# A change to a kernel

A Trainium2 kernel in raw Bass. Each change is traced through the code before it is run; then its result is given, and at the end why.

## The inputs

From the reference program:

~~~python
kernel_name = 'mk_flamingo_gated_d1_seqx_r2_c6c78f'
~~~

The reference program's inputs, by name, type and shape:

~~~text
x: float32 [8, 512, 512]
ctx_1024: float32 [8, 512, 512]
g_xattn: float32 [1]
g_ffn: float32 [1]
L0_xattn_Wq: float32 [512, 512]
L0_xattn_Wk: float32 [512, 512]
L0_xattn_Wv: float32 [512, 512]
L0_xattn_Wo: float32 [512, 512]
L0_xattn_bo: float32 [512]
L0_ffn_gate_w: float32 [512, 8]
L0_ffn_Wu: float32 [8, 512, 128]
L0_ffn_Wv: float32 [8, 512, 128]
L0_ffn_Wo: float32 [8, 128, 512]
~~~

## The kernel

This version passes the check below. Parts that the changes do not touch are left out, as marked.

~~~python
import concourse.bass as bass
from concourse import mybir
from contextlib import ExitStack
F32 = mybir.dt.float32
F16 = mybir.dt.float16
I32 = mybir.dt.int32
U32 = mybir.dt.uint32
ALU = mybir.AluOpType
ACT = mybir.ActivationFunctionType
AXX = mybir.AxisListType.X
P = 128
XS = 16.0
# ... lines 13 to 15 left out
NEWTON = 3
LN_CHAIN = 7 + 2 * NEWTON
class Count:
    def __init__(self, value=0):
        self.set(value, value)
    def set(self, value, parity):
        self.value, self.parity = value, parity
    def take(self, n=1):
        now, self.bank = self.value, self.parity % 2
        self.value, self.parity = now + n, self.parity + n
        return now
def since(eng, sem, count):
    if not isinstance(count, int) or count > 0:
        eng.wait_ge(sem, count)
def layernorm_factors(nc, link, x, stats, work, wi, rs, nb, k):
    v, hv, a, y, d, s, m2 = (work[:, k, n:n + 1] for n in range(7))
    n = x.shape[-1]
    link(nc.vector.bn_stats(stats[:, k, :], x))
    even, odd = (stats[:, k, 1:2], stats[:, k, 2:3]), (stats[:, k, 4:5], stats[:, k, 5:6])
    nc.vector.tensor_tensor(d, even[0], odd[0], ALU.subtract)
    nc.vector.tensor_tensor(s, even[0], odd[0], ALU.add)
    link(nc.vector.scalar_tensor_tensor(out=m2, in0=even[1], scalar=n * EPS, in1=odd[1], op0=ALU.add, op1=ALU.add))
    link(nc.vector.scalar_tensor_tensor(out=a, in0=d, scalar=0.25, in1=d, op0=ALU.mult, op1=ALU.mult))
    link(nc.vector.scalar_tensor_tensor(out=v, in0=m2, scalar=1.0 / n, in1=a, op0=ALU.mult, op1=ALU.add))
    nc.vector.tensor_scalar(hv, v, 0.5, None, ALU.mult)
    link(nc.vector.tensor_scalar(wi[:, k, 0:1].bitcast(U32), v.bitcast(U32), 1, None, ALU.logical_shift_right))
    link(nc.vector.tensor_scalar(y.bitcast(I32), wi[:, k, 0:1], -1.0, RSQRT_SEED, ALU.mult, ALU.add))
    for _ in range(NEWTON):
        link(nc.vector.scalar_tensor_tensor(out=a, in0=y, scalar=hv, in1=y, op0=ALU.mult, op1=ALU.mult))
        link(nc.vector.scalar_tensor_tensor(out=y, in0=a, scalar=-1.5, in1=y, op0=ALU.add, op1=ALU.mult))
    link(nc.vector.tensor_scalar(rs, y, XS * (-1.0) ** NEWTON, None, ALU.mult))
    return nc.vector.scalar_tensor_tensor(out=nb, in0=s, scalar=-0.5, in1=rs, op0=ALU.mult, op1=ALU.mult)
def attention_phase(nc, x, ctx_in, g1, wq, wk, wv, wo, bo, x2_dram, ident):
    B, S, D = x.shape
    HD = 64
    KC = D // P
    TT = S // P
    PAIRS = D // P
    HB = 2 * PAIRS
    SC2 = XS * XS
    SHIFT = 44.0
    QS = 1.0 / WS
# ... lines 58 to 65 stand in the diff
        sb = lambda name, shape, dt=F32: ctx.enter_context(nc.sbuf_tensor(name, shape, dt))
        ps = lambda name, shape, dt=F32: ctx.enter_context(nc.psum_tensor(name, shape, dt))
        sem = lambda name: ctx.enter_context(nc.semaphore(name))
        W = {n: (sb(f"w{n}_hi", [P, KC, D], F16), sb(f"w{n}_lo", [P, KC, D], F16)) for n in "qkvo"}
        x_in = sb("x_in", [P, TT, D])
        c_in = sb("c_in", [P, TT, D])
        xn = sb("xn", [P, 2, D])
        xT = [(sb(f"xT_hi{r}", [P, KC, S], F16), sb(f"xT_lo{r}", [P, KC, S], F16)) for r in range(2)]
        cT = [(sb(f"cT_hi{r}", [P, KC, S], F16), sb(f"cT_lo{r}", [P, KC, S], F16)) for r in range(2)]
        native = {n: (sb(f"{n}_hi", [P, S], F16), sb(f"{n}_lo", [P, S], F16)) for n in "qk"}
        K1, K2, Q1, Q2 = (sb(n, [P, 4, 2, S], F16) for n in ("K1", "K2", "Q1", "Q2"))
        V = sb("V", [P, 2, TT, HB, 2 * HD + 1], F16)
        P32 = sb("P32", [P, TT, S])
        Ph = sb("Ph", [P, 2, TT, S], F16)
        Pl = sb("Pl", [P, 2, TT, S], F16)
        O = [sb(f"O{r}", [P, TT, D]) for r in range(2)]
        oT = (sb("oT_hi", [P, KC, P], F16), sb("oT_lo", [P, KC, P], F16))
        xr = sb("xr", [P, 2, D])
        xb = sb("xb", [P, 2, D])
        x2t = sb("x2t", [P, 2, D])
# ... lines 86 to 96 stand in the diff
        rec = sb("rec", [P, 2, TT])
        ST = ps("ST", [P, 2, S])
        MX = ps("MX", [P, 2, S])
        PV = ps("PV", [P, 2, 4, P])
        G = ps("G", [P, 2, S])
        stage = {"q": P32, "k": O[0], "v": O[1], "o": P32}
        w_ld = {n: sem(f"w{n}_loaded") for n in "qkvo"}
        w_hi = sem("weight_hi_done")
        w_ready = sem("weights_ready")
        const_ld = sem("constants_loaded")
        tanh_done = sem("gate_tanh_done")
# ... lines 108 to 113 stand in the diff
        ln_ready = sem("ln_factors_ready")
        xn_ready = sem("xn_ready")
        chain = sem("vector_chain")
        filled = sem("general_bank_filled")
        hi_done = sem("hi_part_written")
        evacuated = sem("general_bank_evacuated")
        qk_dma = [sem(f"qk_arranged{s}") for s in range(4)]
        m_dma = [sem(f"max_rows_placed{s}") for s in range(4)]
        mx_filled = sem("max_scores_filled")
        mx_taken = sem("row_max_taken")
        mneg_ready = sem("negated_max_ready")
        st_filled = sem("scores_filled")
        p_ready = sem("probs_f32_ready")
        ph_ready = sem("probs_hi_ready")
        pl_vec = sem("probs_lo_first_half")
        pl_pool = sem("probs_lo_second_half")
# ... lines 130 to 134 left out
        def at_batch(unit, b):
            unit.set(b * BATCH_UNITS + (PRE_UNITS - 8), PRE_UNITS - 8)
        def slot_and_use(b, j):
            return j % 4, b + j // 4 + 1
        def batches(eng, unit, step):
            for j in range(4):
                step(0, j)
            with eng.Fori(0, (B - 4) // 2) as i:
# ... lines 143 to 147 left out
            for b in range(B - 3, B):
# ... lines 149 to 151 left out
        block = ctx.enter_context(nc.Block())
        @block.sync
        def _(sp):
            for r in range(2):
                sp.sem_inc(x2_st[r], 16)
            def load_tile(b, t):
                sp.dma_start(x_in[:, t, :], xt[b, t]).then_inc(x_ld[t], 16)
                sp.dma_start(c_in[:, t, :], ct[b, t]).then_inc(c_ld[t], 16)
            def arrange(b, j, uq):
                s, use = slot_and_use(b, j)
                for n, (one, two) in (("q", (Q1, Q2)), ("k", (K1, K2))):
                    sp.wait_ge(evacuated, uq + 1 + (n == "k"))
                    hi, lo = native[n]
                    E, Od = slice(0, HD), slice(HD, P)
                    moves = [(one, E, 0, hi, E), (one, Od, 0, hi if n == "q" else lo, E),
                             (one, Od, 1, hi, Od), (one, E, 1, hi if n == "q" else lo, Od),
# ... lines 168 to 176 stand in the diff
            for t in range(TT):
                load_tile(0, t)
                if t == 0:
                    sp.dma_start(stage["q"][:], wq.rearrange("(c p) n -> p c n", p=P)).then_inc(w_ld["q"], 16)
                    sp.dma_start(stage["k"][:], wk.rearrange("(c p) n -> p c n", p=P)).then_inc(w_ld["k"], 16)
                    sp.dma_start(stage["v"][:], wv.rearrange("(c p) n -> p c n", p=P)).then_inc(w_ld["v"], 16)
            sp.dma_start(bo_b[:], bo.rearrange("(a n) -> a n", a=1).to_broadcast([P, D])).then_inc(const_ld, 16)
            sp.dma_start(gate[:, 0:1], g1.rearrange("(a n) -> a n", a=1).to_broadcast([P, 1])).then_inc(const_ld, 16)
            sp.wait_ge(w_ready, 1)
            sp.dma_start(stage["o"][:], wo.rearrange("(c p) n -> p c n", p=P)).then_inc(w_ld["o"], 16)
            u = 3 * TT
# ... lines 188 to 194 stand in the diff
                more = not known or b < B - 1
                if j == 0 and known and b == 0:
                    for t in range(TT):
                        load_tile(1, t)
                uq = unit.take() if more or j < 2 else None
                uk = unit.take() if more or j < 2 else None
                w = not known or b > 0
                if w:
                    since(sp, x2_st[j % 2], (b * 2 - 1 + j // 2) * 16)
                    sp.dma_start(xr[:, j % 2, :], xt[b - 1, j]).then_inc(xr_ld[j % 2], 16)
                if uq is not None:
                    arrange(b, j + 2, uq)
                if w:
# ... lines 208 to 216 stand in the diff
                if w:
                    sp.wait_ge(evacuated, unit.take() + 1)
                    sp.dma_start(x2t_d[b - 1, j], x2t[:, j % 2, :]).then_inc(x2_st[j % 2], 16)
                if more:
                    unit.take(2 if j < 2 else 1)
            batches(sp, lambda b: at_batch(unit, b), step)
            for j in range(4):
                sp.wait_ge(x2_st[j % 2], (B * 2 - 1 + j // 2) * 16)
                sp.dma_start(xr[:, j % 2, :], xt[B - 1, j]).then_inc(xr_ld[j % 2], 16)
                unit.take()
                sp.wait_ge(evacuated, unit.take() + 1)
                sp.dma_start(x2t_d[B - 1, j], x2t[:, j % 2, :]).then_inc(x2_st[j % 2], 16)
            for r in range(2):
                sp.wait_ge(x2_st[r], (B * 2 + 1) * 16)
        @block.gpsimd
        def _(pool):
# ... lines 233 to 235 left out
            def step(b, j, r=0):
                known = isinstance(b, int)
                if not known or b > 0:
                    k = j % 2
                    pool.wait_ge(xr_ld[k], (b * 2 - 1 + j // 2) * 16)
                    since(pool, x2_st[k], (b * 2 - 1 + j // 2) * 16)
                    nc.gpsimd.tensor_tensor(xb[:, k, :], xr[:, k, :], tgbo[:], ALU.add).then_inc(xb_ready, 1)
                for hh in range(2):
                    hd = b * HB + 2 * j + hh
                    for c in (2, 3):
                        pool.wait_ge(ph_ready, hd * 4 + c + 1)
                        nc.gpsimd.tensor_tensor(Pl[:, hh, c, :], P32[:, c, :], Ph[:, hh, c, :],
                                                ALU.subtract).then_inc(pl_pool, 1)
            batches(pool, lambda b: None, step)
            for j in range(4):
                k = j % 2
                pool.wait_ge(xr_ld[k], (B * 2 - 1 + j // 2) * 16)
                pool.wait_ge(x2_st[k], (B * 2 - 1 + j // 2) * 16)
                nc.gpsimd.tensor_tensor(xb[:, k, :], xr[:, k, :], tgbo[:], ALU.add).then_inc(xb_ready, 1)
        @block.scalar
        def _(act):
            def hi_part(u, dst, scale):
                act.wait_ge(filled, u + 1)
                src = G[:, unit.bank, :]
                if dst.shape[-1] != S:
                    src = src.rearrange("p (c n) -> p c n", c=dst.shape[1])
                nc.scalar.activation(dst, src, ACT.Copy, scale=scale).then_inc(hi_done, 1)
# ... lines 263 to 269 stand in the diff
                for c in chunks:
                    act.wait_ge(st_filled, hd * 4 + c + 1)
                    since(act, pl_vec if c < 2 else pl_pool, hd * 2 + c % 2 - 1)
                    nc.scalar.activation(P32[:, c, :], ST[:, c % 2, :], ACT.Exp,
                                         scale=0.125 / SC2).then_inc(p_ready, 1)
                    since(act, pv_done, hd - 1)
                    nc.scalar.activation(Ph[:, hh, c, :], ST[:, c % 2, :], ACT.Exp,
                                         scale=0.125 / SC2).then_inc(ph_ready, 1)
            def weight_hi(n):
                act.wait_ge(w_ld[n], 16)
                nc.scalar.activation(W[n][0][:], stage[n][:], ACT.Copy, scale=WS).then_inc(w_hi, 1)
            weight_hi("q")
            weight_hi("k")
            unit = Count(0)
            def transposed(b, t, r):
                for dst, scale in ((xT[r][0], 1.0), (cT[r][0], XS)):
                    hi_part(unit.take(), dst[:, :, t * P:(t + 1) * P], scale)
            for t in range(TT):
                normalise(t, t)
                transposed(0, t, 0)
            weight_hi("v")
            weight_hi("o")
            act.wait_ge(const_ld, 32)
            nc.scalar.activation(gate[:, 1:2], gate[:, 0:1], ACT.Tanh).then_inc(tanh_done, 1)
            for t in range(TT):
                u = unit.take()
                act.wait_ge(filled, u + 1)
                nc.scalar.activation(v_view(0, t, False), G[:, unit.bank, :].rearrange("p (h d) -> p h d", d=HD),
                                     ACT.Copy, scale=QS).then_inc(hi_done, 1)
            for pair in range(2):
                for n in "qk":
# ... lines 301 to 307 stand in the diff
                w = not known or b > 0
                nr = 1 - r
                hd = b * HB + 2 * j
                def project_hi(n):
                    if more or j < 2:
                        s, use = slot_and_use(b, j + 1)
                        act.wait_ge(qk_dma[s], use * QK_DMAS * 16)
                        hi_part(unit.take(), native[n][0][:], QS)
                def side(t):
                    if j < 2:
                        transposed(b, t, nr)
                    else:
                        u = unit.take()
                        act.wait_ge(filled, u + 1)
                        nc.scalar.activation(v_view(nr, t, False), G[:, unit.bank, :].rearrange("p (h d) -> p h d", d=HD),
                                             ACT.Copy, scale=QS).then_inc(hi_done, 1)
                exps(hd, 0, 0, 1)
# ... lines 325 to 331 stand in the diff
                    hi_part(unit.take(), oT[0][:], 1.0)
# ... lines 333 to 342 stand in the diff
                exps(hd + 1, 1, 3)
                if more:
                    side(2 * (j % 2) + 1)
            batches(act, lambda b: at_batch(unit, b), step)
            for j in range(4):
                hi_part(unit.take(), oT[0][:], 1.0)
                unit.take()
        @block.vector
        def _(dve):
            links = Count(0)
            def link(ins):
                ins.then_inc(chain, 1)
                dve.wait_ge(chain, links.take() + 1)
            unit = Count(0)
            hi = Count(0)
            def lo_part(dst, hi_view, scale):
                u = unit.take()
                dve.wait_ge(hi_done, hi.take() + 1)
                src = G[:, unit.bank, :]
                if dst.shape[-1] != S:
                    src = src.rearrange("p (c n) -> p c n", c=dst.shape[1])
                nc.vector.scalar_tensor_tensor(out=dst, in0=src, scalar=scale, in1=hi_view,
# ... lines 365 to 385 stand in the diff
                    lo_part(lo_t[:, :, c], hi_t[:, :, c], scale)
            def v_lo(t, r):
                u = unit.take()
                dve.wait_ge(hi_done, hi.take() + 1)
                nc.vector.scalar_tensor_tensor(
                    out=V[:, r, t, :, HD + 1:], in0=G[:, unit.bank, :].rearrange("p (h d) -> p h d", d=HD), scalar=QS,
                    in1=V[:, r, t, :, 0:HD], op0=ALU.mult, op1=ALU.subtract).then_inc(evacuated, 1)
            def head_out(hd, j, hh, r):
                dve.wait_ge(pv_done, hd + 1)
                link(nc.vector.reciprocal(rec[:, hh, :], PV[:, hh, :, HD:HD + 1].rearrange("p t o -> p (t o)")))
                h = 2 * j + hh
                nc.vector.tensor_tensor(O[r][:, :, h * HD:(h + 1) * HD], PV[:, hh, :, 0:HD],
                                        rec[:, hh, :].unsqueeze(2).to_broadcast([P, TT, HD]),
                                        ALU.mult).then_inc(o_ready, 1)
            def probs_lo(hd, hh, c):
                dve.wait_ge(ph_ready, hd * 4 + c + 1)
                nc.vector.tensor_tensor(Pl[:, hh, c, :], P32[:, c, :], Ph[:, hh, c, :],
                                        ALU.subtract).then_inc(pl_vec, 1)
            def x2_rows(w, j, uses):
                u = unit.take()
                dve.wait_ge(filled, u + 1)
                dve.wait_ge(xb_ready, w + 1)
                since(dve, x2_st[j % 2], uses)
                nc.vector.scalar_tensor_tensor(out=x2t[:, j % 2, :], in0=G[:, unit.bank, :], scalar=gate[:, 2:3],
                                               in1=xb[:, j % 2, :], op0=ALU.mult, op1=ALU.add).then_inc(evacuated, 1)
            def weight_lo(n, k):
                dve.wait_ge(w_hi, k + 1)
                nc.vector.scalar_tensor_tensor(out=W[n][1][:].rearrange("p c n -> p (c n)"),
# ... lines 414 to 420 stand in the diff
                nc.vector.memset(Q2[dp, :, h, :], 0.0).then_inc(init_done, 1)
            dve.wait_ge(init_done, 4)
            for h, row in ((0, HD), (1, 0)):
                nc.vector.memset(K2[row:row + 1, :, h, :], SC2).then_inc(init_done, 1)
            nc.vector.memset(V[:, :, :, :, HD:HD + 1], 1.0).then_inc(init_done, 1)
            weight_lo("q", 0)
# ... lines 427 to 435 stand in the diff
            nc.vector.tensor_scalar(gate[:, 2:3], gate[:, 1:2], 1.0 / (XS * WS), None, ALU.mult).then_inc(gate_ready, 1)
            dve.wait_ge(gate_ready, 1)
            for t in range(TT):
                v_lo(t, 0)
            for pair in range(2):
# ... lines 441 to 470 stand in the diff
                maxima(4, 5)
                probs_lo(hd, 0, 1)
# ... lines 473 to 490 stand in the diff
                head_out(hd, j, 0, r)
                if more:
                    side(2 * (j % 2) + 1)
# ... lines 494 to 500 stand in the diff
                lo_part(oT[1][:], oT[0][:], 1.0)
                x2_rows(B * 4 - 4 + j, j, (B * 2 - 1 + j // 2) * 16)
        @block.tensor
        def _(pe):
            unit = Count(0)
            def bank():
                u = unit.take()
                since(pe, evacuated, u - 1)
                return u, G[:, unit.bank, :]
            def product(out, parts, n0=0, n1=None):
                n1 = len(parts) if n1 is None else n1
                for n in range(n0, n1):
                    a, m = parts[n]
                    last = nc.tensor.matmul(out, a, m, start=(n == 0), stop=(n == len(parts) - 1))
                return last
            def split_parts(stat, mov):
                return [(stat(a, c), mov(m, c)) for c in range(KC) for a, m in ((0, 0), (0, 1), (1, 0))]
            def transposes(src):
                u, g = bank()
                for c in range(KC):
                    last = nc.tensor.transpose(g[:, c * P:(c + 1) * P], src[:, c * P:(c + 1) * P], ident[:])
                last.then_inc(filled, 1)
            def x_tile(t, n):
                pe.wait_ge(xn_ready, n + 1)
                transposes(xn[:, t % 2, :])
            def c_tile(t, use):
                pe.wait_ge(c_ld[t], use * 16)
                transposes(c_in[:, t, :])
            def qk_parts(n, pair, r):
                act_t = xT[r] if n == "q" else cT[r]
                return split_parts(lambda a, c: W[n][a][:, c, pair * P:(pair + 1) * P],
# ... lines 532 to 548 stand in the diff
                if k == 0:
                    pe.wait_ge(m_dma[j], (b + 1) * 32)
                since(pe, ph_ready, n - 1)
                cols = slice(c * P, (c + 1) * P)
                nc.tensor.matmul(ST[:, c % 2, :], K1[:, j, hh, cols], Q1[:, j, hh, :], start=True, stop=False)
                nc.tensor.matmul(ST[:, c % 2, :], K2[:, j, hh, cols], Q2[:, j, hh, :],
                                 start=False, stop=True).then_inc(st_filled, 1)
            def weighted(hd, h, r, t):
                hh = h % 2
                if t == 0:
                    pe.wait_ge(pl_vec, hd * 2 + 2)
                    pe.wait_ge(pl_pool, hd * 2 + 2)
                    since(pe, o_ready, hd - 1)
                cols = slice(t * P, (t + 1) * P)
                out = PV[:, hh, t, :]
                for c in range(TT):
                    nc.tensor.matmul(out[:, 0:HD + 1], Ph[:, hh, c, cols], V[:, r, c, h, 0:HD + 1],
                                     start=(c == 0), stop=False)
                    nc.tensor.matmul(out[:, 0:HD], Ph[:, hh, c, cols], V[:, r, c, h, HD + 1:],
                                     start=False, stop=False)
                    last = nc.tensor.matmul(out[:, 0:HD + 1], Pl[:, hh, c, cols], V[:, r, c, h, 0:HD + 1],
                                            start=False, stop=(c == TT - 1))
                if t == TT - 1:
                    last.then_inc(pv_done, 1)
            def out_project(split):
                u, g = bank()
                pe.wait_ge(evacuated, split + 1)
                product(g, split_parts(lambda a, c: oT[a][:, c, :],
                                       lambda m, c: W["o"][m][:, c, :])).then_inc(filled, 1)
            for t in range(TT):
                x_tile(t, t)
                c_tile(t, 1)
            pe.wait_ge(w_ready, 3)
            pe.wait_ge(evacuated, 2 * TT)
            for t in range(TT):
                u, g = bank()
                product(g, v_parts(t, 0)).then_inc(filled, 1)
            for pair in range(2):
                for n in "qk":
# ... lines 588 to 595 stand in the diff
                known = isinstance(b, int)
                more = not known or b < B - 1
# ... lines 598 to 610 stand in the diff
                    if j < 2:
                        x_tile(t, b * 4 + 4 + t)
                        c_tile(t, b + 2)
# ... lines 614 to 652 stand in the diff
            batches(pe, lambda b: at_batch(unit, b), step)
            for t in range(TT):
                weighted(B * HB - 1, HB - 1, (B - 1) % 2, t)
            pe.wait_ge(o_ready, B * HB)
            for j in range(4):
                split = unit.value
                transposes(O[(B - 1) % 2][:, j, :])
                out_project(split)
def ffn_phase(nc, x2_dram, g2, gate_w, wu, wv, wo, out, ident):
    T_ALL = x2_dram.shape[0] * x2_dram.shape[1]
    D = x2_dram.shape[2]
    E, _, R = wu.shape
    KC = D // P
    ER = E * R
    HALF = ER // 2
    NH = HALF // P
# ... lines 669 to 672 left out
    with ctx:
        sb = lambda name, shape, dt=F32: ctx.enter_context(nc.sbuf_tensor(name, shape, dt))
        ps = lambda name, shape, dt=F32: ctx.enter_context(nc.psum_tensor(name, shape, dt))
        sem = lambda name: ctx.enter_context(nc.semaphore(name))
# ... lines 677 to 688 left out
        stats = sb("stats2", [P, 2, 6])
        work = sb("work2", [P, 2, 7])
        wi = sb("wi2", [P, 2, 1], I32)
        rs = sb("rs2", [P, 2])
        nb = sb("nb2", [P, 2])
# ... lines 694 to 716 left out
        ln_ready, xn_ready = sem("f_ln_ready"), sem("f_xn_ready")
# ... lines 718 to 725 left out
        def _(sp):
            sp.dma_start(x2s[:, 0, :], x2_d[0]).then_inc(x_ld[0], 16)
            sp.dma_start(g_stage[:].rearrange("p (c e) -> p c e", c=KC),
                         gate_w.rearrange("(c p) e -> p c e", p=P)).then_inc(w_ld["g"], 16)
            for n, w in (("u", wu), ("v", wv)):
                for c in range(KC):
                    sp.dma_start(stage[n][:, c * ER:(c + 1) * ER].rearrange("p (e r) -> p e r", e=E),
                                 w.rearrange("e (c p) r -> c p e r", p=P)[c]).then_inc(w_ld[n], 16)
            sp.dma_start(stage["o"][:].rearrange("p (e n) -> p e n", e=E), wo.rearrange("e r n -> r e n")).then_inc(w_ld["o"], 16)
            sp.dma_start(gate[:, 0:1], g2.rearrange("(a n) -> a n", a=1).to_broadcast([P, 1])).then_inc(const_ld, 16)
            sp.dma_start(x2s[:, 1, :], x2_d[1]).then_inc(x_ld[1], 16)
            def step(t, r, more):
                sp.wait_ge(out_ready, t + 1)
                sp.dma_start(out_d[t], res[:, r, :]).then_inc(st[r], 16)
                if more:
                    sp.dma_start(x2s[:, r, :], x2_d[t + 2]).then_inc(x_ld[r], 16)
            for r in range(2):
                step(r, r, True)
            with sp.Fori(1, TILES // 2 - 1) as i:
# ... lines 745 to 748 left out
            for r in range(2):
                sp.wait_ge(st[r], TILES // 2 * 16)
# ... lines 751 to 755 left out
        def _(act):
            def front(t, r):
                act.wait_ge(ln_ready, t + 1)
                nc.scalar.activation(xn[:, r, :], x2s[:, r, :], ACT.Identity, scale=rs[:, r:r + 1],
                                     bias=nb[:, r:r + 1]).then_inc(xn_ready, 1)
# ... lines 761 to 764 left out
            def experts(t, r, h):
                n = t * 2 + h
                act.wait_ge(uv_filled, n + 1)
                nc.scalar.activation(th[:, h, :], U[:, h, :], ACT.Tanh, scale=0.5 / (XS * WS)).then_inc(tanh_ready, 1)
                act.wait_ge(ts_filled, n + 1)
                nc.scalar.activation(sT[0][:, h].rearrange("p c n -> p (c n)"), TS[:], ACT.Copy).then_inc(s_hi, 1)
            def weight_hi(n, dst):
                act.wait_ge(w_ld[n], 16 * (KC if n in "uv" else 1))
                nc.scalar.activation(dst, (g_stage if n == "g" else stage[n])[:], ACT.Copy, scale=WS).then_inc(w_hi, 1)
# ... lines 774 to 779 left out
            def step(t, r, more):
                experts(t, r, 0)
                if more:
# ... lines 783 to 792 left out
        def _(dve):
            links = Count(0)
            def link(ins):
                ins.then_inc(chain, 1)
                dve.wait_ge(chain, links.take() + 1)
# ... lines 798 to 801 left out
            def front(t, r, use):
                dve.wait_ge(x_ld[r], use * 16)
                layernorm_factors(nc, link, x2s[:, r, :], stats, work, wi, rs[:, r:r + 1], nb[:, r:r + 1],
                                  r).then_inc(ln_ready, 1)
# ... lines 806 to 809 left out
                link(nc.vector.tensor_scalar(lg[:, r, :], L[:], 1.0 / (XS * WS), None, ALU.mult))
                nc.vector.tensor_copy(took[:], lg[:, r, 0:1])
                link(nc.vector.max(top[:, r, :], lg[:, r, :]))
                nc.vector.tensor_tensor(df[:, r, 0:1], top[:, r, 1:2], top[:, r, 0:1], ALU.subtract).then_inc(diff_ready, 1)
                link(nc.vector.max_index(idx[:, r, :], top[:, r, :], lg[:, r, :]))
                link(nc.vector.tensor_copy(idf[:, r, :], idx[:, r, 0:2]))
                dve.wait_ge(exp_ready, t + 1)
                link(nc.vector.tensor_scalar(df[:, r, 3:4], df[:, r, 1:2], 1.0, None, ALU.add))
                link(nc.vector.reciprocal(df[:, r, 2:3], df[:, r, 3:4]))
                link(nc.vector.tensor_tensor(df[:, r, 3:4], df[:, r, 1:2], df[:, r, 2:3], ALU.mult))
# ... lines 820 to 822 left out
                link(last)
                link(nc.vector.tensor_tensor(cw[:, r, 0, :], cw[:, r, 0, :], cw[:, r, 1, :], ALU.add))
                nc.vector.tensor_scalar(cw[:, r, 1, :], cw[:, r, 0, :], XS * 0.5 / (XS * WS) ** 2, None,
                                        ALU.mult).then_inc(cw_ready, 1)
            def product(t, r, h):
                n = t * 2 + h
                dve.wait_ge(tanh_ready, n + 1)
                link(nc.vector.scalar_tensor_tensor(out=a_sb[:, h, :], in0=th[:, h, :], scalar=1.0, in1=U[:, h, :],
# ... lines 831 to 850 left out
            FRONT = links.value
            STEP = FRONT + 2
            def step(t, r, use, more, stored):
                product(t, r, 0)
                product_lo(t * 2, 0)
                if more:
                    front(t + 1, 1 - r, use)
# ... lines 858 to 860 left out
                since(dve, st[r], stored * 16)
                nc.vector.scalar_tensor_tensor(out=res[:, r, :], in0=Y[:], scalar=gate[:, 2:3], in1=x2s[:, r, :],
                                               op0=ALU.mult, op1=ALU.add).then_inc(out_ready, 1)
            for r in range(2):
                links.set(FRONT + r * STEP, 0)
                step(r, r, 1 + r, True, 0)
            with dve.Fori(1, TILES // 2 - 1) as i:
                for r in range(2):
                    links.set(i * (2 * STEP) + (FRONT + r * STEP), 0)
                    step(i * 2 + r, r, i + (1 + r), True, i)
            links.set((TILES - 2) * STEP + FRONT, 0)
# ... lines 872 to 874 left out
        def _(pe):
# ... lines 876 to 881 left out
            def front(t, r):
                pe.wait_ge(xn_ready, t + 1)
                since(pe, tr_lo, t)
                for c in range(KC):
                    last = nc.tensor.transpose(TR[:, c * P:(c + 1) * P], xn[:, r, c * P:(c + 1) * P], ident[:])
                last.then_inc(tr_filled, 1)
            def logits(t, r):
                pe.wait_ge(tr_lo, t + 1)
                since(pe, cw_ready, t)
                split(L[:], lambda a, c: xT[a][:, r, c, :], lambda m, c: Wg[m][:, c, :], KC,
                      exact=True).then_inc(lg_filled, 1)
            def up(t, r, h):
                since(pe, s_ready, (t - 1) * 2 + h + 1)
# ... lines 895 to 898 left out
            def s_transposes(n, h):
                pe.wait_ge(s_ready, n + 1)
                since(pe, s_lo, n)
                for c in range(NH):
                    last = nc.tensor.transpose(TS[:, c * P:(c + 1) * P], sw[:, h, c * P:(c + 1) * P], ident[:])
                last.then_inc(ts_filled, 1)
            def down(n, t, h):
                pe.wait_ge(s_lo, n + 1)
                if h == 0:
                    since(pe, out_ready, t)
# ... lines 909 to 918 left out
            def step(t, r, more):
                s_transposes(t * 2, 0)
                if more:
                    front(t + 1, 1 - r)
                down(t * 2, t, 0)
                if more:
# ... lines 925 to 928 left out
                if more:
# ... lines 930 to 937 left out
def program(nc, x, ctx_1024, g_xattn, g_ffn, wq, wk, wv, wo, bo, gate_w, wu, wvf, wof, out):
    x2_dram = nc.dram_tensor("x2_scratch", tuple(x.shape), F32, kind="Internal").ap()
    with nc.sbuf_tensor("identity", [P, P], F32) as ident, nc.semaphore("identity_ready") as ident_ready:
        with nc.Block() as block:
            @block.gpsimd
            def _(pool):
                nc.gpsimd.memset(ident[:], 1.0).then_inc(ident_ready, 1)
                pool.wait_ge(ident_ready, 1)
                nc.gpsimd.affine_select(out=ident[:], in_=ident[:], compare_op=ALU.is_equal, fill=0.0, base=0,
                                        pattern=[[-1, P]], channel_multiplier=1).then_inc(ident_ready, 1)
                pool.wait_ge(ident_ready, 2)
        attention_phase(nc, x, ctx_1024, g_xattn, wq, wk, wv, wo, bo, x2_dram, ident)
        ffn_phase(nc, x2_dram, g_ffn, gate_w, wu, wvf, wof, out, ident)
# ... lines 951 to 967 left out
~~~

## The check

Each version is built for the chip and then run in the instruction-level simulator with its race detector on. The run must end, and the outputs must be finite and agree with the reference within bounds. A version can fail by a data race, a semaphore race, a deadlock, NaN or inf, wrong values, a read of memory that it has not written, or a refusal by the build. The simulator fills memory that was never written with NaN and refuses most reads of bytes that still belong to an earlier tile.

## Change 1, to the kernel above

~~~diff
--- before.py
+++ after.py
@@ -58,8 +58,9 @@
     xt = x.rearrange("b (t p) d -> b t p d", p=P)
     ct = ctx_in.rearrange("b (t p) d -> b t p d", p=P)
     x2t_d = x2_dram.rearrange("b (t p) d -> b t p d", p=P)
-    PRE_UNITS = 4 * TT // 2 + TT + 4 + 1
-    BATCH_UNITS = 2 * 9 + 2 * 7
+    PRE_UNITS = 2 * TT + TT + 4
+    BATCH_UNITS = 2 * 8 + 2 * 6
+    MX_UNITS = 2 * TT + 1
     PRE_HI, BATCH_HI = 2 * TT + TT + 4, 24
     ctx = ExitStack()
     with ctx:
@@ -86,11 +87,11 @@
         tgbo = sb("tgbo", [P, D])
         bo_b = sb("bo_b", [P, D])
         gate = sb("gate1", [P, 3])
-        stats = sb("stats", [P, 2, 6])
-        work = sb("work", [P, 2, 7])
-        wi = sb("wi", [P, 2, 1], I32)
-        rs = sb("rs", [P, 2])
-        nb = sb("nb", [P, 2])
+        stats = sb("stats", [P, TT, 6])
+        work = sb("work", [P, TT, 7])
+        wi = sb("wi", [P, TT, 1], I32)
+        rs = sb("rs", [P, TT])
+        nb = sb("nb", [P, TT])
         mx = sb("mx", [P, 2, TT])
         mneg = sb("mneg", [P, 2 * TT])
         mrow = sb("mrow", [2 * TT, P], F16)
@@ -108,6 +109,7 @@
         gate_ready = sem("gate_ready")
         tgbo_ready = sem("gated_bias_ready")
         init_done = sem("pads_written")
+        mrow_ready = sem("max_rows_ready")
         x_ld = [sem(f"x_loaded{t}") for t in range(TT)]
         c_ld = [sem(f"ctx_loaded{t}") for t in range(TT)]
         xr_ld = [sem(f"xr_loaded{r}") for r in range(2)]
@@ -168,9 +170,9 @@
                              (two, E, 0, lo if n == "q" else hi, E), (two, Od, 1, lo if n == "q" else hi, Od)]
                     for dst, dp, h, src, sp_ in moves:
                         sp.dma_start(dst[dp, s, h, :], src[sp_, :]).then_inc(qk_dma[s], 16)
-            def max_rows(b, j, umt):
+            def max_rows(b, j):
                 s, use = slot_and_use(b, j)
-                sp.wait_ge(evacuated, umt + 1)
+                sp.wait_ge(mrow_ready, b * PAIRS + j + 1)
                 for h, row in ((0, HD), (1, 0)):
                     sp.dma_start(Q2[row:row + 1, s, h, :].rearrange("p (a c) -> p a c", a=TT),
                                  mrow[TT * h:TT * h + TT, :]).then_inc(m_dma[s], 16)
@@ -188,7 +190,7 @@
             sp.wait_ge(init_done, 4)
             arrange(0, 0, u)
             arrange(0, 1, u + 2)
-            max_rows(0, 0, u + 4)
+            max_rows(0, 0)
             unit = Count(PRE_UNITS)
             def step(b, j, r=0):
                 known = isinstance(b, int)
@@ -208,9 +210,8 @@
                     unit.take()
                 if more:
                     unit.take(2 if j < 2 else 1)
-                umt = unit.take() if more or j < 3 else None
-                if umt is not None:
-                    max_rows(b, j + 1, umt)
+                if more or j < 3:
+                    max_rows(b, j + 1)
                 if j >= 2 and (not known or b < B - 2):
                     for t in (2 * j - 4, 2 * j - 3):
                         load_tile(b + 2, t)
@@ -263,7 +264,7 @@
             def normalise(n, t):
                 act.wait_ge(ln_ready, n + 1)
                 nc.scalar.activation(xn[:, t % 2, :], x_in[:, t, :], ACT.Identity,
-                                     scale=rs[:, t % 2:t % 2 + 1], bias=nb[:, t % 2:t % 2 + 1]).then_inc(xn_ready, 1)
+                                     scale=rs[:, t:t + 1], bias=nb[:, t:t + 1]).then_inc(xn_ready, 1)
             def v_view(r, t, lo):
                 return V[:, r, t, :, (HD + 1 if lo else 0):(2 * HD + 1 if lo else HD)]
             def exps(hd, hh, *chunks):
@@ -301,7 +302,6 @@
                     if pair:
                         act.wait_ge(qk_dma[0], QK_DMAS * 16)
                     hi_part(unit.take(), native[n][0][:], QS)
-            unit.take()
             def step(b, j, r=0):
                 known = isinstance(b, int)
                 more = not known or b < B - 1
@@ -325,7 +325,8 @@
                 project_hi("q")
                 exps(hd, 0, 2, 3)
                 if more and j < 2:
-                    normalise(b * 4 + 4 + 2 * j, 2 * j)
+                    for t in (2 * j, 2 * j + 1):
+                        normalise(b * 4 + 4 + t, t)
                 project_hi("k")
                 exps(hd + 1, 1, 0)
                 if w:
@@ -333,10 +334,6 @@
                 exps(hd + 1, 1, 1)
                 if more:
                     side(2 * (j % 2))
-                if more or j < 3:
-                    unit.take()
-                if more and j < 2:
-                    normalise(b * 4 + 5 + 2 * j, 2 * j + 1)
                 exps(hd + 1, 1, 2)
                 if w:
                     unit.take()
@@ -365,21 +362,18 @@
                                                op0=ALU.mult, op1=ALU.subtract).then_inc(evacuated, 1)
             def factors(n, t, use):
                 dve.wait_ge(x_ld[t], use * 16)
-                k = t % 2
-                layernorm_factors(nc, link, x_in[:, t, :], stats, work, wi,
-                                  rs[:, k:k + 1], nb[:, k:k + 1], k).then_inc(ln_ready, 1)
-            def row_max(n, k):
+                layernorm_factors(nc, link, x_in[:, t, :], stats, work, wi, rs[:, t:t + 1], nb[:, t:t + 1], t).then_inc(ln_ready, 1)
+            def row_max(n, k, odd):
                 dve.wait_ge(mx_filled, n + 1)
-                nc.vector.tensor_reduce(out=mx[:, k // TT, k % TT:k % TT + 1], in_=MX[:, k % 2, :], axis=AXX,
+                nc.vector.tensor_reduce(out=mx[:, k // TT, k % TT:k % TT + 1], in_=MX[:, (k + odd) % 2, :], axis=AXX,
                                         op=ALU.max).then_inc(mx_taken, 1)
             def negate(n):
                 dve.wait_ge(mx_taken, n)
                 nc.vector.tensor_scalar(mneg[:], mx[:].rearrange("p h t -> p (h t)"), -1.0 / SC2, SHIFT,
                                         ALU.mult, ALU.add).then_inc(mneg_ready, 1)
-            def max_rows():
-                u = unit.take()
-                dve.wait_ge(filled, u + 1)
-                nc.vector.tensor_copy(mrow[:], G[0:2 * TT, unit.bank, 0:P]).then_inc(evacuated, 1)
+            def max_rows(n, odd):
+                dve.wait_ge(mx_filled, n + 1)
+                nc.vector.tensor_copy(mrow[:], MX[0:2 * TT, odd, 0:P]).then_inc(mrow_ready, 1)
             def transposed(t, r):
                 for (hi_t, lo_t), scale in ((xT[r], 1.0), (cT[r], XS)):
                     c = slice(t * P, (t + 1) * P)
@@ -414,7 +408,7 @@
                                                in0=stage[n][:].rearrange("p c n -> p (c n)"), scalar=WS,
                                                in1=W[n][0][:].rearrange("p c n -> p (c n)"),
                                                op0=ALU.mult, op1=ALU.subtract).then_inc(w_ready, 1)
-            for t in range(2):
+            for t in range(TT):
                 factors(t, t, 1)
             for h, dp in ((0, slice(HD, P)), (1, slice(0, HD))):
                 nc.vector.memset(K2[dp, :, h, :], 0.0).then_inc(init_done, 1)
@@ -427,9 +421,6 @@
             weight_lo("k", 1)
             for t in range(TT):
                 transposed(t, 0)
-                if t < 2:
-                    dve.wait_ge(xn_ready, t + 1)
-                    factors(t + 2, t + 2, 1)
             weight_lo("v", 2)
             weight_lo("o", 3)
             dve.wait_ge(tanh_done, 1)
@@ -441,30 +432,29 @@
                 for n in "qk":
                     lo_part(native[n][1][:], native[n][0][:], QS)
             for k in range(8):
-                row_max(k, k)
+                row_max(k, k, 0)
             negate(8)
-            max_rows()
+            max_rows(8, 0)
+            for t in (0, 1):
+                factors(0, t, 2)
             def step(b, j, r=0):
                 known = isinstance(b, int)
                 more = not known or b < B - 1
                 w = not known or b > 0
                 nr = 1 - r
                 hd = b * HB + 2 * j
-                mxn = b * 32 + 8 * (j + 1)
+                mxn = (b * PAIRS + (j + 1)) * MX_UNITS
+                odd = (j + 1) % 2
                 nmax = more or j < 3
                 def maxima(*ks):
                     for k in ks:
                         if nmax:
-                            row_max(mxn + k, k)
+                            row_max(mxn + k, k, odd)
                 def side(t):
                     transposed(t, nr) if j < 2 else v_lo(t, nr)
                 def proj_lo(n):
                     if more or j < 2:
                         lo_part(native[n][1][:], native[n][0][:], QS)
-                def next_factors(k):
-                    if more and j < 2:
-                        dve.wait_ge(xn_ready, b * 4 + 2 * j + 3 + k)
-                        factors(0, 2 * j + k, b + 2)
                 maxima(0, 1, 2, 3)
                 probs_lo(hd, 0, 0)
                 proj_lo("q")
@@ -473,18 +463,22 @@
                 maxima(6, 7)
                 if nmax:
                     negate(mxn + 8)
-                next_factors(0)
+                proj_lo("k")
                 if w or j:
                     head_out(hd - 1, (j - 1) % 4, 1, r if j else nr)
-                proj_lo("k")
-                next_factors(1)
+                if nmax:
+                    max_rows(mxn + 8, odd)
                 if w:
                     lo_part(oT[1][:], oT[0][:], 1.0)
                 probs_lo(hd + 1, 1, 0)
                 if more:
                     side(2 * (j % 2))
-                if nmax:
-                    max_rows()
+                if j == 0 and more:
+                    for t in (2, 3):
+                        factors(0, t, b + 2)
+                if j == 3 and (not known or b < B - 2):
+                    for t in (0, 1):
+                        factors(0, t, b + 3)
                 probs_lo(hd + 1, 1, 1)
                 if w:
                     x2_rows(b * 4 - 4 + j, j, (b * 2 - 1 + j // 2) * 16)
@@ -494,7 +488,7 @@
             def at_counts(b):
                 at_batch(unit, b)
                 hi.value = b * BATCH_HI + (PRE_HI - 4)
-                links.value = b * (HB + TT * LN_CHAIN) + (TT * LN_CHAIN - 1)
+                links.value = b * (HB + TT * LN_CHAIN) + ((TT + 2) * LN_CHAIN - 1)
             batches(dve, at_counts, step)
             head_out(B * HB - 1, 3, 1, (B - 1) % 2)
             for j in range(4):
@@ -532,17 +526,19 @@
                                    lambda m, c: act_t[m][:, c, :])
             def v_parts(t, r):
                 return split_parts(lambda a, c: cT[r][a][:, c, t * P:(t + 1) * P], lambda m, c: W["v"][m][:, c, :])
-            def row_max_scores(n, k, s, use):
+            def row_max_scores(n, k, s, use, odd, pair):
                 h, t = k // TT, k % TT
                 if k == 0:
                     pe.wait_ge(qk_dma[s], use * QK_DMAS * 16)
-                since(pe, mx_taken, n - 1)
-                nc.tensor.matmul(MX[:, k % 2, :], Q1[:, s, h, t * P:(t + 1) * P], K1[:, s, h, :],
+                if k == 1:
+                    since(pe, mrow_ready, pair)
+                else:
+                    since(pe, mx_taken, pair * (2 * TT) + k - (1 if k > 1 else 0))
+                nc.tensor.matmul(MX[:, (k + odd) % 2, :], Q1[:, s, h, t * P:(t + 1) * P], K1[:, s, h, :],
                                  start=True, stop=True).then_inc(mx_filled, 1)
-            def max_transpose(pairs_before):
-                u, g = bank()
-                pe.wait_ge(mneg_ready, pairs_before + 1)
-                nc.tensor.transpose(g[0:2 * TT, 0:P], mneg[:], ident[:]).then_inc(filled, 1)
+            def max_transpose(pair, odd):
+                pe.wait_ge(mneg_ready, pair + 1)
+                nc.tensor.transpose(MX[0:2 * TT, odd, 0:P], mneg[:], ident[:]).then_inc(mx_filled, 1)
             def scores(b, j, k):
                 hh, c = divmod(k, TT)
                 n = b * (HB * TT) + 8 * j + k
@@ -588,8 +584,8 @@
                     u, g = bank()
                     product(g, qk_parts(n, pair, 0)).then_inc(filled, 1)
             for k in range(8):
-                row_max_scores(k, k, 0, 1)
-            max_transpose(0)
+                row_max_scores(k, k, 0, 1, 0, 0)
+            max_transpose(0, 0)
             pe.wait_ge(init_done, 7)
             pe.wait_ge(w_ready, 4)
             def step(b, j, r=0):
@@ -598,13 +594,13 @@
                 w = not known or b > 0
                 nr = 1 - r
                 hd = b * HB + 2 * j
-                mxn = b * 32 + 8 * (j + 1)
+                odd = (j + 1) % 2
                 s, use = slot_and_use(b, j + 1)
                 qk_r = r if j < 2 else nr
                 def maxima(*ks):
                     for k in ks:
                         if more or j < 3:
-                            row_max_scores(mxn + k, k, s, use)
+                            row_max_scores(0, k, s, use, odd, b * PAIRS + (j + 1))
                 proj = more or j < 2
                 parts = {n: qk_parts(n, (j + 2) % 4, qk_r) for n in "qk"}
                 def side(t):
@@ -614,39 +610,42 @@
                     else:
                         u, g = bank()
                         product(g, v_parts(t, nr)).then_inc(filled, 1)
+                def last_head(*ts):
+                    for t in ts:
+                        if w or j:
+                            weighted(hd - 1, (2 * j - 1) % HB, r if j else nr, t)
                 for k in range(4):
+                    n = "qk"[k // 2]
                     scores(b, j, k)
                     maxima(2 * k)
                     if proj and k % 2 == 0:
-                        n = "qk"[k // 2]
                         u, g = bank()
                         if j == 2 and k == 0:
                             pe.wait_ge(evacuated, u)
                         product(g, parts[n], 0, 6)
                     maxima(2 * k + 1)
-                    if w or j:
-                        weighted(hd - 1, (2 * j - 1) % HB, r if j else nr, k)
+                    if k % 2 == 0:
+                        last_head(k // 2)
                     if proj and k % 2 == 1:
                         product(g, parts[n], 6).then_inc(filled, 1)
                 scores(b, j, 4)
+                last_head(2, 3)
                 if w:
                     pe.wait_ge(o_ready, b * HB)
                     split = unit.value
                     transposes(O[nr][:, j, :])
-                if more and j >= 2:
+                if more or j < 3:
+                    max_transpose(b * PAIRS + j + 1, odd)
+                scores(b, j, 5)
+                if more:
                     side(2 * (j % 2))
-                scores(b, j, 5)
+                scores(b, j, 6)
                 weighted(hd, 2 * j, r, 0)
-                if more and j < 2:
-                    side(2 * (j % 2))
-                if more or j < 3:
-                    max_transpose(b * 4 + j + 1)
                 weighted(hd, 2 * j, r, 1)
-                scores(b, j, 6)
                 if w:
                     out_project(split)
+                scores(b, j, 7)
                 weighted(hd, 2 * j, r, 2)
-                scores(b, j, 7)
                 weighted(hd, 2 * j, r, 3)
                 if more:
                     side(2 * (j % 2) + 1)
~~~

### Trace

1. Hunks in order.
   - Constants: PRE_UNITS, BATCH_UNITS, a new MX_UNITS = 2*TT+1.
   - stats, work, wi, rs, nb grow from 2 to TT slots.
   - New semaphore mrow_ready.
   - Sync: max_rows waits on mrow_ready and no longer on evacuated; umt is gone.
   - Scalar: normalise indexes rs/nb by t; one pre-loop unit.take() and the one per step go; both normalise calls stand together.
   - Vector: factors indexed by t; row_max takes odd; max_rows reads MX; factors run ahead; mxn becomes (b*PAIRS+j+1)*MX_UNITS; links formula moves.
   - Tensor: row_max_scores waits on mrow_ready or mx_taken; max_transpose writes MX and bumps mx_filled; last_head, side and max_transpose are reordered.

2. G unit counts. ST holds S fp32 per bank and the code treats S = 512, so TT = 4; PAIRS = 4 is implied by slot_and_use and `range(4)`, HB = 8. Before the loop: 8 transposes, 4 V products, 4 q/k products = 16 = PRE_UNITS. A step takes 2 (q,k) + 1 (split) + 1 (out_project) + side: 4 units for j<2, 2 otherwise, so 8,8,6,6 = 28 = BATCH_UNITS. Batch 0 lacks 8, and at_batch(1) = 28+8 = 36 = 16+20. The order q, k, split, side, out_project, side is the same on Tensor, Scalar and Vector; Sync takes the same number in the same order. The G numbering agrees.

3. LayerNorm slots and order. ln_ready: 4 increments before the loop, then batch 1 tiles 0,1 (5,6), then at step j=0 tiles 2,3 (7,8). Scalar at b=0, j=0 waits 4+t+1 = 5, 6; at j=1 it waits 7, 8. Each is supplied by an earlier Vector point. Can two adjacent normalise calls overwrite xn that Tensor still reads? Scalar's preceding `transposed` calls wait filled of the previous even and odd x tiles, so both slots are free.

4. x_in loads. `for t in (0, 1): factors(0, t, 2)` waits x_ld[t] >= 32. Sync issues load_tile(1,t) at step (0,0), after max_rows(0,0), which waits mrow_ready >= 1. Vector issues `max_rows(8, 0)` ahead of those factors, so the increment comes first and there is no cycle there.

5. MX banks. Pair 0 (odd 0): k=0..7 use banks 0,1,...,1 and the transpose uses bank 0. Pair 1 (odd 1): k=0 uses bank 1, last held by k=7 of pair 0, and Tensor waits mx_taken >= 1*8+0 = 8, which covers it. k=1 uses bank 0, held by the transpose, and waits mrow_ready >= 1. k=2 waits mx_taken >= 9, so k=0 of pair 1 is taken. k=7 waits 8+7-1 = 14, which covers k=5. The transpose follows mneg_ready >= 2. Bank reuse is ordered. The PSUM page of the Trainium skill says two engines on one bank and quadrant at once raise a collision; here each reuse waits for the reader.

6. mx_filled counts. Tensor bumps it 8 times for k and once for the transpose: 9 per pair. Pair 0: Vector row_max waits 1..8, max_rows(8,0) waits 9. Pair 1: mxn = 9, row_max waits 10..17, max_rows(17,1) waits 18. These match MX_UNITS.

7. Which other semaphore receives mxn? `negate(mxn + 8)` is untouched in the diff, and its body is `dve.wait_ge(mx_taken, n)`. mx_taken is incremented only in row_max, by `.then_inc(mx_taken, 1)`: 8 per pair; the transpose adds nothing to it, since max_rows increments mrow_ready. Before the loop: negate(8), mx_taken reaches 8, the wait passes. At b=0, j=0: mxn = (0*4+1)*9 = 9 and the call is negate(17). By then Vector has issued maxima(0..3), (4,5), (6,7): 8 more increments, total 16. The old formula b*32+8*(j+1) gave 8+8 = 16, because mx_filled and mx_taken then counted alike. Now the wait asks for 17.

8. Can the seventeenth increment arrive from elsewhere? Only Vector's next row_max, in step j=1, makes it, and it stands behind the wait in Vector's own stream. No other printed engine increments mx_taken. Vector therefore stops for ever at step (0,0). What follows: mneg_ready stays at 1, Tensor's max_transpose(1, 1) waits mneg_ready >= 2 and stops; Sync's max_rows(0,1) waits mrow_ready >= 2 and stops; Scalar runs out of st_filled or filled. The gap would also grow by one each pair, so no later trip escapes.

9. Is anything met before that point? Does Vector reach it? probs_lo(0,0,0) waits ph_ready 1, which comes from scores(0,0,0), which waits m_dma[0] >= 32, from max_rows(0,0) on Sync; supplied. proj_lo("q") waits hi_done from Scalar's project_hi("q"), whose qk_dma[1] comes from arrange(0,1,14), supplied. maxima(4..7) need Tensor's k=4..7, which it issues inside the loop of four before anything that depends on negate. So Vector arrives at negate(17).

10. Operands of the new accesses. The transpose into MX[0:8, odd, 0:128] is fp32 inside one bank, and mrow is an SBUF fp16 destination read from PSUM by Vector, which the Trainium skill's PSUM page allows. mneg is written by negate before the transpose. Overwriting mrow for pair 1 would follow probs_lo, which follows m_dma[0] through the scores, so no early race there.

11. links at the end. Before batch b the formula assumes 4b+6 factors. Through batch B-2 the real number is 4B, since j==3 of B-2 skips its two, while the formula at b = B-1 gives 4B+2. If at_counts is called for B-1, link would also wait too high by 2*13. The body of that loop is left out, so this is not decided, and it lies far behind step 7.

12. Weighing: the wait negate(17) against 16 increments is certain on every schedule, in the first step of batch 0. Bank reuse, unit counts and LayerNorm slots up to there are ordered, so no race or bad read is expected first. The forecast is a hang of Vector on mx_taken, with Tensor and Sync waiting behind it.

Verdict before the run: it deadlocks (chance of passing: 3 in 100).

### Result

The version deadlocked.

~~~text
DeadlockException: Deadlock detected!
simulate(): machine quiescent with 35 timeline(s) still parked — deadlock:
  core 0 I-1311: parked on SemWait { wait: SyncWait { sync_type: semaphore, id: 140, ant_name: Some("scores_filled"), wait_mode: sem_ge_imm, wait_value: Some(6), wait_reg: None }, receive_overhead_ns: 4 }
  core 0 I-136: parked on SemWait { wait: SyncWait { sync_type: semaphore, id: 128, ant_name: Some("general_bank_evacuated"), wait_mode: sem_ge_imm, wait_value: Some(18), wait_reg: None }, receive_overhead_ns: 0 }
  core 0 I-3263: parked on SemWait { wait: SyncWait { sync_type: semaphore, id: 138, ant_name: Some("row_max_taken"), wait_mode: sem_ge_imm, wait_value: Some(17), wait_reg: None }, receive_overhead_ns: 7 }
[cut]
~~~

## Trying a fix

Step 7 found it: row_max_taken parks at 17, negate(mxn + 8), against 16 increments; the message is cut. negate needs eight per pair, while mx_filled keeps nine. Step 11's links excess of 26 at B - 1 likely hangs later, so at_counts drops the two skipped factors there.

~~~diff
--- before.py
+++ after.py
@@ -463,5 +463,5 @@
                 maxima(6, 7)
                 if nmax:
-                    negate(mxn + 8)
+                    negate(b * (PAIRS * 2 * TT) + 2 * TT * (j + 2))
                 proj_lo("k")
                 if w or j:
@@ -489,5 +489,6 @@
                 at_batch(unit, b)
                 hi.value = b * BATCH_HI + (PRE_HI - 4)
-                links.value = b * (HB + TT * LN_CHAIN) + ((TT + 2) * LN_CHAIN - 1)
+                early = 0 if isinstance(b, int) and b == B - 1 else 2
+                links.value = b * (HB + TT * LN_CHAIN) + ((TT + early) * LN_CHAIN - 1)
             batches(dve, at_counts, step)
             head_out(B * HB - 1, 3, 1, (B - 1) % 2)
~~~

At step (0,0) negate now waits for 16, at (0,1) for 24, exactly the row maxima issued by then. The links base at B - 1 becomes the real 4B factors plus 8(B - 1) - 1 head links; if at_counts is never called there, the new branch does nothing. The remaining risk is an ordering fault in the reordered Tensor or Vector steps that the early hang hid; recounted bank, unit and LayerNorm waits show none. Chance of passing: 85 in 100.

The patched version passed the check.

The run ended and passed, which confirms the `negate` count. It does not test the `at_counts` hunk alone: that hunk guesses at the left-out loop of `batches`, and does nothing if `at_counts` is never called for B - 1. The patch cures the fault and gives up no overlap or part of the change. The patched version was not run on a chip.

## Why change 1 failed

The deciding rule is the code's arithmetic: a wait above every increment that can precede it never ends. Before the change one base number was right, because `mx_filled` and `mx_taken` both rose 8 per pair; the new transpose raises only the first. A chip would hang too; the Trainium skill on debugging hangs lists unsatisfiable semaphore waits as a cause.

The trace in hindsight. The forecast was right, and step 7 decided it.

Step 8 is false in "Sync's max_rows(0,1) waits mrow_ready >= 2 and stops": in step (0,0) `arrange(b, j + 2, uq)` comes first, with uq = 16, and its k part waits `evacuated` >= 18. Vector has made only 17, because `proj_lo("k")` follows `negate`. Step 8's "Scalar runs out of st_filled or filled" is settled as `scores_filled` 6: Tensor likely stops at `max_transpose`, before `scores(b, j, 5)`.

Step 11 left the excess of 2*13 = 26 links open because the loop that calls `at_counts` is left out. The patched version removes that excess by setting `early` to 0 at `b == B - 1`. The hang there was not run.

To carry over. When a change adds an event to one semaphore's count per round, look up every use of the shared base number and recount each semaphore it feeds. When work is moved a round ahead, recount at the last round, where it is skipped.
